# A change to a kernel

A Trainium2 kernel in raw Bass. Each change is traced through the code before it is run; then its result is given, and at the end why.

## The inputs

From the reference program:

~~~python
kernel_name = 'mk_lm_tower_d1_tok_ids4096_r4_dd9431'
~~~

The reference program's inputs, by name, type and shape:

~~~text
x: int32 [2, 2048]
L0_tok_W: float32 [1024, 4100]
L0_tok_b: float32 [1024]
L0_attn_w_qkv: float32 [1536, 1024]
L0_attn_b_qkv: float32 [1536]
L0_attn_w_o: float32 [1024, 1024]
L0_attn_b_o: float32 [1024]
L0_ffn_W_base: float32 [1024, 1024]
L0_ffn_b_base: float32 [1024]
L0_ffn_enc0: float32 [32, 1024]
L0_ffn_enc1: float32 [8, 1024]
L0_ffn_coefs0: float32 [3, 1024, 32]
L0_ffn_coefs1: float32 [3, 1024, 8]
L0_ffn_mask0: bool [3, 1024, 32]
L0_ffn_mask1: bool [3, 1024, 8]
~~~

## The kernel

This version passes the check below. Parts that the changes do not touch are left out, as marked.

~~~python
from contextlib import ExitStack
import numpy as np
import concourse.bass as bass
from concourse import mybir
P = 128
F32 = mybir.dt.float32
F32R = mybir.dt.float32r
BF16 = mybir.dt.bfloat16
I32 = mybir.dt.int32
U8 = mybir.dt.uint8
ALU = mybir.AluOpType
ACT = mybir.ActivationFunctionType
AX = mybir.AxisListType.X
BATCH, SEQ, D, VOCAB, ORDER = 2, 2048, 1024, 1024, 4
HEADS, KV_HEADS, HD = 32, 8, 32
GROUP = HEADS // KV_HEADS
Q_DIM, KV_DIM = HEADS * HD, KV_HEADS * HD
QKV_DIM = Q_DIM + 2 * KV_DIM
EPS = 1e-5
R0, R1, E = 32, 8, 3
R = R0 + R1
SCALING = 16.0 / 32.0
DC = D // P
TOKENS = BATCH * SEQ
CT = 512
CHUNKS = TOKENS // CT
TPC = CT // P
QK_TILES = (Q_DIM + KV_DIM) // P
# ... lines 29 to 36 stand in the diff
GROUPS = ALL_HEADS // GROUP
MASKED = -1e30
K_ROWS, M_ROW = 96, 96
class Steps:
    def __init__(self, eng, sem, base):
        self.eng, self.sem, self.at = eng, sem, base
    def do(self, ins):
        self.at = self.at + 1
        ins.then_inc(self.sem, 1)
        self.eng.wait_ge(self.sem, self.at)
def pass_waits(eng, passed):
    eng.sem_inc(passed, 1)
def part_a(nc, x_ctx, tables, tok_b, w_qkv_t, b_qk, b_v, rope, h_dram, q_hi, q_lo, k_hi, k_lo, v_dram, ident_in):
    with ExitStack() as ctx:
        sb = lambda n, s, d: ctx.enter_context(nc.sbuf_tensor(n, s, d))
        sem = lambda n: ctx.enter_context(nc.semaphore(n))
        w_hi = sb("w_hi", [P, DC, QKV_DIM], F32R)
# ... lines 54 to 73 stand in the diff
        std = sb("std", [P, 1], F32)
# ... lines 75 to 81 stand in the diff
        v_ps = ctx.enter_context(nc.psum_tensor("v_ps", [P, 2, 512], F32))
# ... lines 83 to 91 stand in the diff
        qk_ready, qf_done = sem("qk_ready"), sem("qf_done")
        rot_step, rot_done = sem("rot_step"), sem("rot_done")
        rhi_done, rlo_done = sem("rhi_done"), sem("rlo_done")
        rot_stored = [sem(f"rot_stored{s}") for s in range(2)]
# ... lines 96 to 108 stand in the diff
            sp.dma_start(bv[:], b_v.rearrange("(a d) -> a d", a=1).broadcast_to([P, KV_DIM])).then_inc(consts, 16)
            for c in range(DC):
                if c >= W_SLOTS:
                    sp.wait_ge(w_lo_done, c - W_SLOTS + 1)
                sp.dma_start(w_in[c % W_SLOTS], w_qkv_t[c * P:(c + 1) * P, :]).then_inc(w_loaded[c % W_SLOTS], 16)
# ... lines 114 to 184 stand in the diff
            act.wait_ge(consts, 64)
            def deviation(m, t):
                act.wait_ge(var_ready, m * TPC + t + 1)
# ... lines 188 to 237 stand in the diff
                                        ALU.subtract).then_inc(w_lo_done, 1)
            dve.wait_ge(consts, 64)
            LN_STEPS, ROT_STEPS = 4, 3
# ... lines 241 to 247 stand in the diff
                step.do(nc.vector.bn_stats(stats[:, 0, :], h[:, 0:512]))
                step.do(nc.vector.bn_stats(stats[:, 1, :], h[:, 512:1024]))
                pass_waits(dve, dve_passed)
# ... lines 251 to 261 stand in the diff
                sl = slice(t * P, (t + 1) * P)
                nc.vector.tensor_tensor(x_lo[:, :, sl], tr_ps[:, t % 2], x_hi[:, :, sl].bitcast(F32),
                                        ALU.subtract).then_inc(x_lo_done, 1)
            swap = [i ^ 1 for i in range(32)]
            def rotate(n, f):
# ... lines 267 to 273 stand in the diff
                step.do(nc.vector.stream_shuffle(qsw[:, s, :], qf[:, s, :], swap))
                step.do(nc.vector.tensor_tensor(qsw[:, s, :], qsw[:, s, :], tab[:, 1, :], ALU.mult))
                step.do(nc.vector.tensor_tensor(qrot[:, s, :], qf[:, s, :], tab[:, 0, :], ALU.mult))
                nc.vector.tensor_tensor(qrot[:, s, :], qrot[:, s, :], qsw[:, s, :], ALU.add).then_inc(rot_done, 1)
            def rot_low(n, f):
                dve.wait_ge(rhi_done, n * QK_TILES + f + 1)
                nc.vector.tensor_tensor(rot_lo[:, f % 2, :], qrot[:, f % 2, :], rot_hi[:, f % 2, :].bitcast(F32),
# ... lines 281 to 352 stand in the diff
    return [(c, kc, t, h) for c in range(QC) for kc in range(c + 1) for t in range(TPC) for h in range(GROUP)]
QW = CT // 2
QH = SEQ // QW
STEPS, MAXES = score_steps(), max_units()
NS, NM = len(STEPS), len(MAXES)
FIRST_OF = [min(s for s, (c, _) in enumerate(STEPS) if c == k) for k in range(QH)]
LAST_OF = [max(s for s, (c, _) in enumerate(STEPS) if c == k) for k in range(QH)]
LAST_OF_ROWS = [LAST_OF[2 * k + 1] for k in range(QC)]
FIRST_OF_ROWS = [FIRST_OF[2 * k] for k in range(QC)]
K_LAST = [max(s for s, (_, i) in enumerate(STEPS) if i // 2 == k) for k in range(QC)]
K_FIRST = [min(s for s, (_, i) in enumerate(STEPS) if i // 2 == k) for k in range(QC)]
SLOTS, SUM_SLOTS = 8, 4
SCORE_SLOTS, MAX_BANKS = 2, 3
LAG = 3
LEAD, FIRST_LEAD = 18, 12
TURN_AFTER = 5
def max_entries():
    ends = [max(n for n, u in enumerate(MAXES) if u[0] == c) for c in range(QC)]
    entries = []
    for n in range(NM):
        for c in range(QC - 1):
# ... lines 374 to 376 left out
    return entries + [(NS - 1, "turn", QC - 1)]
ENTRIES = max_entries()
NE = len(ENTRIES)
AT_STEP = [[n for n, e in enumerate(ENTRIES) if e[0] == k] for k in range(NS)]
TURN_OF = [[n for n, e in enumerate(ENTRIES) if e[1:] == ("turn", c)][0] for c in range(QC)]
K_MAX_LAST = [max(n for n, e in enumerate(ENTRIES) if e[1] == "max" and MAXES[e[2]][1] == k) for k in range(QC)]
LAST_MAX = [max(n for n, u in enumerate(MAXES) if u[0] == c) for c in range(QC)]
def entries_in(s, first, last):
    lead = lambda k: min(FIRST_LEAD + k + k // 3, k + LEAD) if first else k + LEAD
    return [(k // NS, n) for k in range(lead(s), lead(s + 1)) if k < NS or not last for n in AT_STEP[k % NS]]
def part_b(nc, q_hi, q_lo, k_hi, k_lo, v_dram, o_dram, den_dram, ident_in, mask_qk, mask_kq):
    with ExitStack() as ctx:
        sb = lambda n, s, d: ctx.enter_context(nc.sbuf_tensor(n, s, d))
        sem = lambda n: ctx.enter_context(nc.semaphore(n))
        qs = [sb(f"qs{c}", [P, GROUP, CT], F32R) for c in range(QC)]
        k_max = sb("k_max", [P, SEQ], F32R)
        k_score = sb("k_score", [P, SEQ], F32R)
        vs = sb("vs", [P, QT, HD], F32)
        ones = sb("ones", [P, HD], F32)
# ... lines 396 to 398 left out
        mpart = sb("mpart", [P, GROUP * TPC, QC], F32)
# ... lines 400 to 402 left out
        ident = sb("ident_b", [P, P], F32)
# ... lines 404 to 407 left out
        mx_ps = ctx.enter_context(nc.psum_tensor("mx_ps", [P, MAX_BANKS, CT], F32))
        od_ps = ctx.enter_context(nc.psum_tensor("od_ps", [P, 2, QW], F32))
        q_loaded = [sem(f"q_loaded{c}") for c in range(QC)]
        k_max_loaded = [sem(f"k_max_loaded{c}") for c in range(QC)]
        k_score_loaded = [sem(f"k_score_loaded{c}") for c in range(QC)]
        v_loaded = [sem(f"v_loaded{c}") for c in range(QC)]
# ... lines 414 to 417 left out
        sum_done, batch_done = sem("sum_done"), sem("batch_done")
        od_copied = sem("od_copied")
        stored = [sem(f"stored{s}") for s in range(2)]
        LOAD, STORE = 3 * 16, 2 * 16
        block = ctx.enter_context(nc.Block())
        def groups(group):
            for g in range(GROUPS):
                group(g, g == 0, g == GROUPS - 1)
        @block.sync
        def _(sp):
            def load_q(g, c):
                for r, q in enumerate((q_hi, q_hi, q_lo)):
                    rows = q[g * P:(g + 1) * P, c * CT:(c + 1) * CT]
                    sp.dma_start(qs[c][r * HD:(r + 1) * HD].bitcast(F32), rows.rearrange("(h d) t -> d h t", d=HD)
                                 ).then_inc(q_loaded[c], 16)
            def load_k(dst, g, c, loaded):
                for r, k in enumerate((k_hi, k_lo, k_hi)):
# ... lines 435 to 442 stand in the diff
                             ).then_inc(stored[c % 2], 16)
                sp.dma_start(den_dram[g * GROUP:(g + 1) * GROUP, c * QW:(c + 1) * QW], od_sb[0:P:HD, c % 2, 1, :]
                             ).then_inc(stored[c % 2], 16)
            def send_rows(g, c):
                sp.wait_ge(m_hi_done, g * QC + c + 1)
                for r, m in enumerate((m_hi, m_lo)):
                    if r == 1:
                        sp.wait_ge(max_done, g * NE + TURN_OF[c] + 1)
                    sp.dma_start(qs[c][M_ROW + r:M_ROW + r + 1].bitcast(F32).rearrange("a h (t p) -> a (h t) p", p=P),
                                 m[:].bitcast(F32)).then_inc(m_rows, 16)
            def group(g, first, last):
                def after_scores(s):
                    sp.wait_ge(st_ready, 2 * (g * NS + s + 1))
                def next_q(c):
                    if not last:
                        after_scores(LAST_OF_ROWS[c])
                        load_q(g + 1, c)
                def next_k_max(c):
                    if not last:
                        sp.wait_ge(max_ready, g * NE + K_MAX_LAST[c] + 1)
                        load_k(k_max, g + 1, c, k_max_loaded)
                def next_k_score(c):
                    if not last:
                        after_scores(K_LAST[c])
                        load_k(k_score, g + 1, c, k_score_loaded)
                def next_v(c):
                    if not last:
# ... lines 470 to 472 left out
                if not first:
# ... lines 474 to 487 left out
                if not last:
                    send_rows(g + 1, 0)
                store(g, 5)
                if not last:
# ... lines 492 to 506 left out
            sp.dma_start(ident[:], ident_in).then_inc(consts, 16)
# ... lines 508 to 517 left out
            for s in range(2):
                sp.wait_ge(stored[s], STORE * GROUPS * QH // 2)
        @block.gpsimd
        def _(pool):
            pool.wait_ge(consts, 80)
            nc.gpsimd.tensor_copy(masks[:], consts_in[:]).then_inc(consts_done, 1)
            def pair_sum(g, s):
                c, i = STEPS[s]
                n, lo = g * NS + s, P if i == c else 0
# ... lines 527 to 530 left out
                nc.gpsimd.tensor_tensor(sums[:, n % SUM_SLOTS, :, lo:QW], a, b, ALU.add).then_inc(sum_done, 1)
# ... lines 532 to 535 left out
        def _(act):
            def exps(g, s, half):
                c, i = STEPS[s]
                n, lo = g * NS + s, P if i == c and half == 1 else 0
# ... lines 540 to 542 left out
                nc.scalar.activation(probs[:, n % SLOTS, half, :, lo:QW], st_ps[:, half, :, lo:QW], ACT.Exp,
                                     scale=float(HD) ** -0.5).then_inc(exp_done, 1)
# ... lines 545 to 559 left out
        def _(dve):
            nc.vector.memset(k_score[M_ROW:P, :].bitcast(F32), 1.0).then_inc(ones_done, 1)
            nc.vector.memset(ones[:], 1.0).then_inc(ones_done, 1)
            def row_max(g, n, unit):
# ... lines 564 to 566 left out
                if unit - 1 in LAST_MAX or (unit == 0 and g > 0):
                    dve.wait_ge(max_all, g * QC + c)
# ... lines 569 to 573 left out
            def maxima_rows(g, n, c):
# ... lines 575 to 577 left out
                if g * QC + c > 0:
                    dve.wait_ge(m_rows, 32 * (g * QC + c))
                nc.vector.tensor_scalar(m_hi[:], mt_ps, -1.0, None, ALU.mult).then_inc(m_hi_done, 1)
                dve.wait_ge(m_hi_done, g * QC + c + 1)
                nc.vector.scalar_tensor_tensor(m_lo[:], mt_ps, -1.0, m_hi[:].bitcast(F32),
                                               ALU.mult, ALU.subtract).then_inc(max_done, 1)
# ... lines 584 to 598 left out
        def _(pe):
            pe.wait_ge(consts_done, 1)
            pe.wait_ge(ones_done, 2)
            def row_scores(g, e, unit):
# ... lines 603 to 610 left out
                mm = nc.tensor.matmul(out, qs[c][0:K_ROWS, h, t * P:(t + 1) * P],
                                      k_max[0:K_ROWS, kc * CT:kc * CT + w], start=True, stop=not diagonal)
                if diagonal:
                    mm = nc.tensor.matmul(out[:, w - P:w], ident_m, mqk, start=False, stop=True)
                mm.then_inc(max_ready, 1)
            def turn(g, e, c):
                pe.wait_ge(max_all, g * QC + c + 1)
                nc.tensor.transpose(mx_ps[0:GROUP * TPC, e % MAX_BANKS, 0:P], mcol[:], ident[:]).then_inc(max_ready, 1)
# ... lines 619 to 627 left out
            def scores(g, s, half):
                c, i = STEPS[s]
                n, kt, diagonal = g * NS + s, 2 * i + half, i == c
                lo = P if diagonal and half == 1 else 0
                if s in FIRST_OF_ROWS and half == 0:
                    pe.wait_ge(m_rows, 32 * (g * QC + FIRST_OF_ROWS.index(s) + 1))
# ... lines 634 to 637 left out
                at = c % 2 * QW
                for h in range(0, GROUP, 2):
                    out = st_ps[:, half, h:h + 2, :]
                    mm = nc.tensor.matmul(out[:, :, lo:QW], k_score[0:M_ROW + 2, kt * P:(kt + 1) * P],
                                          qs[c // 2][0:M_ROW + 2, h:h + 2, at + lo:at + QW], start=True,
                                          stop=not diagonal)
                    if diagonal:
                        mm = nc.tensor.matmul(out[:, :, lo:lo + P], ident_m, mkq, start=False, stop=True)
                mm.then_inc(st_ready, 1)
            def values(g, s):
                c, i = STEPS[s]
                n = g * NS + s
                if s in K_FIRST:
                    pe.wait_ge(v_loaded[i // 2], 16 * (g + 1))
                if s in FIRST_OF and g * QH + c > 0:
                    pe.wait_ge(od_copied, g * QH + c)
                for k in range(2):
                    lo = P if i == c and k == 1 else 0
                    for h in range(GROUP):
                        nc.tensor.matmul(od_ps[h * HD:(h + 1) * HD, 0, lo:QW], vs[:, 2 * i + k, :],
                                         probs[:, n % SLOTS, k, h, lo:QW], start=s in FIRST_OF and k == 0, stop=False)
            def denominators(g, s):
                c, i = STEPS[s]
                n, lo = g * NS + s, P if i == c else 0
# ... lines 662 to 666 left out
                for h in range(GROUP):
                    mm = nc.tensor.matmul(od_ps[h * HD:(h + 1) * HD, 1, lo:QW], ones[:],
                                          sums[:, n % SUM_SLOTS, h, lo:QW], start=False, stop=s in LAST_OF)
                mm.then_inc(batch_done, 1)
# ... lines 671 to 689 left out
            for s in range(NS - LAG, NS):
                pe.wait_ge(exp_done, 2 * ((GROUPS - 1) * NS + s + 1))
                batch(GROUPS - 1, s)
def part_c(nc, o_dram, den_dram, recip_dram, h_dram, w_o_t, b_o, w_base_t, b_base, enc, coefs, mask,
           fourier_t, ident_in, out):
    with ExitStack() as ctx:
        sb = lambda n, s, d: ctx.enter_context(nc.sbuf_tensor(n, s, d))
        sem = lambda n: ctx.enter_context(nc.semaphore(n))
        w_hi = sb("wc_hi", [P, 2, DC, D], F32R)
        w_lo = sb("wc_lo", [P, 2, DC, D], F32R)
# ... lines 700 to 703 left out
        xn = sb("xn_c", [P, D], F32)
        a_hi, a_lo = sb("a_hi", [P, DC, P], F32R), sb("a_lo", [P, DC, P], F32R)
        x_hi, x_lo = sb("xc_hi", [P, DC, P], F32R), sb("xc_lo", [P, DC, P], F32R)
        bo, bb = sb("bo", [P, D], F32), sb("bb", [P, D], F32)
        ident = sb("ident_c", [P, P], F32)
        stats, mv = sb("stats_c", [P, 2, 6], F32), sb("mv_c", [P, 2], F32)
        var, std, rstd = sb("var_c", [P, 1], F32), sb("std_c", [P, 1], F32), sb("rstd_c", [P, 1], F32)
# ... lines 711 to 721 left out
        t2_ps = ctx.enter_context(nc.psum_tensor("t2_ps", [P, DC, P], F32))
        o_ps = ctx.enter_context(nc.psum_tensor("oc_ps", [P, D], F32))
# ... lines 724 to 730 left out
        w_hi_done, w_lo_done = sem("wc_hi_done"), sem("wc_lo_done")
# ... lines 732 to 737 left out
        xn_ready, t2_ready = sem("xn_ready_c"), sem("t2_ready")
        x_hi_done, x_lo_done, f_ready = sem("xc_hi_done"), sem("xc_lo_done"), sem("f_ready")
        out_done, dve_passed = sem("out_done"), sem("dve_passed_c")
        out_stored = [sem(f"out_stored{s}") for s in range(2)]
        EMPTY = 16
# ... lines 743 to 755 left out
        def _(sp):
            for e in range(E):
                for dst, src in ((cf, coefs), (mk8[:], mask)):
                    sp.dma_start(dst[:, :, e], src[e].rearrange("(c p) r -> p c r", p=P)).then_inc(coefs_in, 16)
# ... lines 760 to 763 left out
            def load_w(n):
                if n >= 3:
                    sp.wait_ge(w_lo_done, n - 2)
# ... lines 767 to 775 left out
            sp.dma_start(ident[:], ident_in).then_inc(consts, 16)
            for dst, b in ((bo, b_o), (bb, b_base)):
                sp.dma_start(dst[:], b.rearrange("(a d) -> a d", a=1).broadcast_to([P, D])).then_inc(consts, 16)
# ... lines 779 to 784 left out
            def load_h(t, s):
                sp.dma_start(h_in[:, s, :], h_dram[bass.ds(t * P, P), :]).then_inc(h_loaded[s], 16)
            def load_o(t, s):
# ... lines 788 to 790 left out
                by_head = part.rearrange("(c j) t -> j c t", j=P // HD)
# ... lines 792 to 802 left out
            sp.wait_ge(w_lo_done, NW)
            load_h(1, 1)
            def tile(t, s, first, last):
# ... lines 806 to 811 left out
                sp.dma_start(out[bass.ds(t * P, P), :], h1[:, s, :]).then_inc(out_stored[s], 16)
# ... lines 813 to 817 left out
            for s in range(2):
                sp.wait_ge(out_stored[s], EMPTY + 16 * TILES // 2)
        @block.gpsimd
        def _(pool):
            pool.wait_ge(consts, 64)
            def tile(t, s, first, last):
                pool.wait_ge(h_loaded[s], 16 * loads_of(t, s))
                nc.gpsimd.tensor_tensor(h_in[:, s, :], h_in[:, s, :], bo[:], ALU.add).then_inc(hb_done, 1)
                pool.wait_ge(xn_ready, t + 1)
                nc.gpsimd.tensor_tensor(h1[:, s, :], h1[:, s, :], bb[:], ALU.add).then_inc(h1b_done, 1)
            tiles(pool, tile)
        @block.scalar
        def _(act):
            for s in range(2):
                act.sem_inc(out_stored[s], EMPTY)
            for c in range(NW):
# ... lines 834 to 838 left out
                nc.scalar.copy(w_hi[:, l, k, :], w_in[c % 3]).then_inc(w_hi_done, 1)
# ... lines 840 to 844 left out
            def tile(t, s, first, last):
# ... lines 846 to 850 left out
                nc.scalar.copy(x_hi[:], t2_ps[:]).then_inc(x_hi_done, 1)
# ... lines 852 to 854 left out
        def _(dve):
            dve.sem_inc(out_done, ONE)
# ... lines 857 to 864 left out
            def w_low(c):
                dve.wait_ge(w_hi_done, c + 1)
                nc.vector.tensor_tensor(w_lo[:, c // DC, c % DC, :], w_in[c % 3],
                                        w_hi[:, c // DC, c % DC, :].bitcast(F32), ALU.subtract).then_inc(w_lo_done, 1)
# ... lines 869 to 871 left out
            nc.vector.tensor_scalar(tw, o_ps[0:R, :], SCALING, None, ALU.mult).then_inc(tw_done, 1)
            for c in range(DC + 1):
                if c < DC:
# ... lines 875 to 877 left out
                    nc.vector.tensor_tensor(w_in[n % 3], w_in[n % 3], delta_ps[c % 2], ALU.add).then_inc(wsum_done, 1)
# ... lines 879 to 881 left out
            def attended(t, s, first):
# ... lines 883 to 885 left out
                nc.vector.tensor_tensor(a_f[:], o_in[:, s, 0], o_in[:, s, 2], ALU.mult).then_inc(a_ready, 1)
# ... lines 887 to 889 left out
            def finish(t, s):
                dve.wait_ge(f_ready, t + 1)
                dve.wait_ge(h1b_done, t + 1)
                nc.vector.tensor_tensor(h1[:, s, :], f_ps[:], h1[:, s, :], ALU.add).then_inc(out_done, 1)
            def tile(t, s, first, last):
                dve.wait_ge(o_ready, t + 1)
                dve.wait_ge(hb_done, t + 1)
                dve.wait_ge(out_stored[s], EMPTY + 16 * (loads_of(t, s) - 1))
                nc.vector.tensor_tensor(h1[:, s, :], o_ps[:], h_in[:, s, :], ALU.add).then_inc(h1_done, 1)
# ... lines 899 to 902 left out
                pass_waits(dve, dve_passed)
                st.do(nc.vector.bn_aggr(mv[:], stats[:].rearrange("p a s -> p (a s)")))
                nc.vector.tensor_scalar(var[:], mv[:, 1:2], EPS, None, ALU.add).then_inc(var_ready, 1)
# ... lines 906 to 909 left out
                nc.vector.tensor_scalar(xn[:], h1[:, s, :], mv[:, 0:1], rstd[:], ALU.subtract,
                                        ALU.mult).then_inc(xn_ready, 1)
# ... lines 912 to 914 left out
                if not first:
                    finish(t - 1, 1 - s)
                dve.wait_ge(x_hi_done, t + 1)
                nc.vector.tensor_tensor(x_lo[:], t2_ps[:], x_hi[:].bitcast(F32), ALU.subtract).then_inc(x_lo_done, 1)
# ... lines 919 to 921 left out
            finish(TILES - 1, 1)
        @block.tensor
        def _(pe):
            pe.wait_ge(prep, 4)
            for c in range(DC):
                pe.wait_ge(four_in[c % 3], 16 * (c // 3 + 1))
                for n in range(2):
                    mm = nc.tensor.matmul(o_ps[0:R, n * 512:(n + 1) * 512], wr[:, c, :],
                                          four[c % 3][:, n * 512:(n + 1) * 512], start=(c == 0), stop=(c == DC - 1))
                mm.then_inc(tw_ps_done, 1)
            pe.wait_ge(tw_done, 1)
            pe.wait_ge(consts, 64)
            for c in range(DC):
                if c >= 2:
                    pe.wait_ge(wsum_done, c - 1)
                for n in range(2):
                    mm = nc.tensor.matmul(delta_ps[c % 2][:, n * 512:(n + 1) * 512], enc_sb[:, c * P:(c + 1) * P],
                                          tw[:, n * 512:(n + 1) * 512], start=True, stop=True)
                mm.then_inc(delta_ready, 1)
            pe.wait_ge(w_lo_done, NW)
            def turn_x(t, first):
                pe.wait_ge(xn_ready, t + 1)
                if not first:
                    pe.wait_ge(x_lo_done, t)
                for c in range(DC):
                    mm = nc.tensor.transpose(t2_ps[:, c, :], xn[:, c * P:(c + 1) * P], ident[:])
                mm.then_inc(t2_ready, 1)
            def product(out_ps, x, l, done):
                for c in range(DC):
                    for k, (a, b) in enumerate(((0, 0), (0, 1), (1, 0))):
                        for n in range(2):
                            mm = nc.tensor.matmul(out_ps[:, n * 512:(n + 1) * 512], x[a][:, c, :],
                                                  (w_hi, w_lo)[b][:, l, c, n * 512:(n + 1) * 512],
                                                  start=(c == 0 and k == 0), stop=(c == DC - 1 and k == 2))
                mm.then_inc(done, 1)
            def last_layer(t):
                pe.wait_ge(x_lo_done, t + 1)
                pe.wait_ge(out_done, t + ONE)
                product(f_ps, (x_hi, x_lo), 1, f_ready)
            def tile(t, s, first, last):
                pe.wait_ge(a_lo_done, t + 1)
                if not first:
                    pe.wait_ge(h1_done, t)
                product(o_ps, (a_hi, a_lo), 0, o_ready)
                if not first:
                    last_layer(t - 1)
                turn_x(t, first)
            tiles(pe, tile)
            last_layer(TILES - 1)
def build(nc, x_ctx, t0, t1, t2, t3, tok_b, w_qkv_t, b_qk, b_v, w_o_t, b_o, w_base_t, b_base, enc, coefs, mask,
          rope, fourier_t, ident, mask_qk, mask_kq, out):
    scratch = lambda n, s, d: nc.dram_tensor(n, s, d, kind="Internal").ap()
    h_dram = scratch("h_scratch", [TOKENS, D], F32)
    q_hi = scratch("q_hi_scratch", [BATCH * Q_DIM, SEQ], F32)
# ... lines 976 to 982 stand in the diff
    part_a(nc, x_ctx, (t0, t1, t2, t3), tok_b, w_qkv_t, b_qk, b_v, rope, h_dram, q_hi, q_lo, k_hi, k_lo, v_dram, ident)
    part_b(nc, q_hi, q_lo, k_hi, k_lo, v_dram, o_dram, den_dram, ident, mask_qk, mask_kq)
    part_c(nc, o_dram, den_dram, recip_dram, h_dram, w_o_t, b_o, w_base_t, b_base, enc, coefs, mask,
           fourier_t, ident, out)
def rope_table():
    inv = (1.0 / np.float32(10000.0) ** (np.arange(0, HD, 2, dtype=np.float32) / np.float32(HD))).astype(np.float32)
    ang = np.arange(SEQ, dtype=np.float32)[:, None] * inv[None, :]
    cos, sin = np.cos(ang).T, np.sin(ang).T
    cos = np.repeat(cos, 2, axis=0)
    sin = np.stack([-sin, sin], axis=1).reshape(HD, SEQ)
    tab = np.tile(np.stack([cos, sin], axis=1), (P // HD, 1, 1))
    tab = tab.reshape(P, 2, QC, CT).transpose(2, 0, 1, 3)
    return np.ascontiguousarray(np.concatenate([tab] * BATCH)).astype(np.float32)
def fourier_matrix_t():
    n = D
    o = np.arange(n)
# ... lines 999 to 1006 left out
def kernel(**inputs):
# ... lines 1008 to 1011 left out
    ctx = [np.concatenate([np.full((BATCH, s), VOCAB, x.dtype), x[:, :SEQ - s]], axis=1) for s in (3, 2, 1, 0)]
    ctx = np.stack(ctx, axis=-1).reshape(CHUNKS, TPC, P, ORDER).transpose(2, 0, 1, 3).reshape(P, CHUNKS, TPC * ORDER)
    tok = a["L0_tok_W"].T.reshape(ORDER, VOCAB + 1, VOCAB)
    b_qkv = a["L0_attn_b_qkv"]
    order = np.arange(P)
    arrays = {"x_ctx": ctx}
    arrays.update({f"tok_table{k}": tok[k] for k in range(ORDER)})
    arrays.update({
        "tok_b": a["L0_tok_b"],
        "w_qkv_t": a["L0_attn_w_qkv"].T,
        "b_qk": b_qkv[:Q_DIM + KV_DIM].reshape(QK_TILES, P).T,
        "b_v": b_qkv[Q_DIM + KV_DIM:],
# ... lines 1024 to 1027 left out
        "enc": np.concatenate([a["L0_ffn_enc0"], a["L0_ffn_enc1"]], axis=0),
        "coefs": np.concatenate([a["L0_ffn_coefs0"], a["L0_ffn_coefs1"]], axis=2),
        "mask": np.concatenate([a["L0_ffn_mask0"], a["L0_ffn_mask1"]], axis=2),
        "rope": rope_table(),
        "fourier_t": fourier_matrix_t(),
        "ident": np.eye(P, dtype=np.float32),
# ... lines 1034 to 1046 left out
~~~

## The check

Each version is built for the chip and then run in the instruction-level simulator with its race detector on. The run must end, and the outputs must be finite and agree with the reference within bounds. A version can fail by a data race, a semaphore race, a deadlock, NaN or inf, wrong values, a read of memory that it has not written, or a refusal by the build. The simulator fills memory that was never written with NaN and refuses most reads of bytes that still belong to an earlier tile. The race detector takes semaphore waits and drains, with what follows from them, as order. Queue order serves between TensorE's matmuls and transposes, except in the row-tile case below; on another engine it does not order a compute instruction's write after an earlier compute instruction's read, whatever the distance. It also counts as data races, when nothing orders them, two engines on one PSUM bank and 32-partition quadrant, reads included; two matmuls from different row tiles of one tiling mode into one bank and quadrant; and two Pool instructions in which different Q7 cores both read or both write the same 16 partitions, the cores being counted from each operand's start partition. A wait on an engine's compute instruction covers its earlier compute instructions. Most reads of SBUF or PSUM bytes last written under another tensor's name are refused, padding included.

## Change 1, to the kernel above

~~~diff
--- before.py
+++ after.py
@@ -29,8 +29,7 @@
 Q_TILES = Q_DIM // P
 TILES = TOKENS // P
 W_SLOTS = 4
-V_SLOTS = 4
-NORM_BEHIND = (3, 5, 7, 8)
+NORM_AT, TURN_AT = (1, 3, 5, 7), (5, 7)
 QT = SEQ // P
 QC = SEQ // CT
 ALL_HEADS = BATCH * HEADS
@@ -54,20 +53,18 @@
         w_lo = sb("w_lo", [P, DC, QKV_DIM], F32R)
         x_hi = sb("x_hi", [P, DC, CT], F32R)
         x_lo = sb("x_lo", [P, DC, CT], F32R)
-        hbuf = sb("hbuf", [P, TPC, D], F32)
-        xn = sb("xn", [P, TPC, D], F32)
+        hbuf = sb("hbuf", [P, 2, TPC, D], F32)
         tab = sb("tab", [P, 2, CT], F32)
         rotation = sb("rotation", [P, 6, CT], F32)
         qf, qsw, qrot = (rotation[:, 2 * k:2 * k + 2, :] for k in range(3))
         rot_hi = sb("rot_hi", [P, 2, CT], F32R)
         rot_lo = sb("rot_lo", [P, 2, CT], F32R)
-        vt = sb("vt", [P, V_SLOTS, KV_HEADS, HD], F32)
+        vt = sb("vt", [P, TPC, KV_DIM], F32)
         tokb = sb("tokb", [P, D], F32)
         bqk = sb("bqk", [P, QK_TILES], F32)
         bv = sb("bv", [P, KV_DIM], F32)
         ident = sb("ident", [P, P], F32)
-        idx_all = sb("idx_all", [P, CHUNKS, TPC * ORDER], I32)
-        idx = sb("idx", [P, TPC * ORDER], I32)
+        idx = sb("idx_all", [P, CHUNKS, TPC * ORDER], I32)
         stats = sb("stats", [P, 2, 6], F32)
         mv = sb("mv", [P, 2], F32)
         var = sb("var", [P, 1], F32)
@@ -75,7 +72,7 @@
         rstd = sb("rstd", [P, 2], F32)
         shift = sb("shift", [P, 2], F32)
         w_in = [buf[:, s * QKV_DIM:(s + 1) * QKV_DIM]
-                for buf in (xn[:].rearrange("p t d -> p (t d)"), rotation[:].rearrange("p s t -> p (s t)"))
+                for buf in (hbuf[:, 1].rearrange("p t d -> p (t d)"), rotation[:].rearrange("p s t -> p (s t)"))
                 for s in range(W_SLOTS // 2)]
         tr_ps = ctx.enter_context(nc.psum_tensor("tr_ps", [P, 2, DC, P], F32))
         qk_ps = ctx.enter_context(nc.psum_tensor("qk_ps", [P, 2, CT], F32))
@@ -83,9 +80,9 @@
         consts = sem("consts")
         w_loaded = [sem(f"w_loaded{s}") for s in range(W_SLOTS)]
         w_hi_done, w_lo_done = sem("w_hi_done"), sem("w_lo_done")
-        idx_loaded, idx_copied = sem("idx_loaded"), sem("idx_copied")
+        idx_loaded = sem("idx_loaded")
         gathered = [sem(f"gathered{t}") for t in range(TPC)]
-        h_ready, h_stored = sem("h_ready"), sem("h_stored")
+        h_ready, h_stored = sem("h_ready"), [sem(f"h_stored{t}") for t in range(TPC)]
         ln_step, var_ready, std_ready = sem("ln_step"), sem("var_ready"), sem("std_ready")
         norm_ready, xn_ready, tr_ready = sem("norm_ready"), sem("xn_ready"), sem("tr_ready")
         x_hi_done, x_lo_done = sem("x_hi_done"), sem("x_lo_done")
@@ -96,13 +93,12 @@
         tab_loaded = sem("tab_loaded")
         dve_passed, pool_passed = sem("dve_passed"), sem("pool_passed")
         v_ready, v_done = sem("v_ready"), sem("v_done")
-        v_stored = [sem(f"v_stored{s}") for s in range(V_SLOTS)]
-        EMPTY = 16
-        AHEAD = 2
+        v_stored = [sem(f"v_stored{t}") for t in range(TPC)]
         block = ctx.enter_context(nc.Block())
+        LAST = CHUNKS - 1
         @block.sync
         def _(sp):
-            sp.dma_start(idx_all[:], x_ctx).then_inc(idx_loaded, 16)
+            sp.dma_start(idx[:], x_ctx).then_inc(idx_loaded, 16)
             sp.dma_start(ident[:], ident_in).then_inc(consts, 16)
             sp.dma_start(tokb[:], tok_b.rearrange("(a d) -> a d", a=1).broadcast_to([P, D])).then_inc(consts, 16)
             sp.dma_start(bqk[:], b_qk).then_inc(consts, 16)
@@ -114,71 +110,65 @@
             sp.dma_start(tab[:], rope[0]).then_inc(tab_loaded, 16)
             def store_h(m, t):
                 sp.wait_ge(h_ready, m * TPC + t + 1)
-                sp.dma_start(h_dram[bass.ds(m * CT + t * P, P), :], hbuf[:, t, :]).then_inc(h_stored, 16)
+                sp.dma_start(h_dram[m * CT + t * P:m * CT + (t + 1) * P, :], hbuf[:, m % 2, t, :]
+                             ).then_inc(h_stored[t], 16)
             def store_rotated(n, f):
                 sp.wait_ge(rlo_done, n * QK_TILES + f + 1)
-                hi, lo, row = (q_hi, q_lo, f * P) if f < Q_TILES else (k_hi, k_lo, (f - Q_TILES) * P)
-                at = (slice(None), bass.ds((n % QC) * CT, CT))
+                b, cols = n // QC, slice((n % QC) * CT, (n % QC + 1) * CT)
+                hi, lo, row = (q_hi, q_lo, b * Q_DIM + f * P) if f < Q_TILES else \
+                    (k_hi, k_lo, b * KV_DIM + (f - Q_TILES) * P)
                 for dst, src in ((hi, rot_hi), (lo, rot_lo)):
-                    dst_rows = dst[bass.ds((n // QC) * (Q_DIM if f < Q_TILES else KV_DIM) + row, P), :]
-                    sp.dma_start(dst_rows[at], src[:, f % 2, :].bitcast(F32)).then_inc(rot_stored[f % 2], 16)
-            def chunk(n, last):
-                for f in range(QK_TILES):
-                    if not last and f in NORM_BEHIND:
-                        store_h(n + 1, NORM_BEHIND.index(f))
-                    store_rotated(n, f)
-                if not last:
-                    sp.wait_ge(rot_done, (n + 1) * QK_TILES + AHEAD)
-                    sp.dma_start(tab[:], rope[n + 1]).then_inc(tab_loaded, 16)
-                for t in range(TPC):
-                    sp.wait_ge(v_done, n * TPC + t + 1 + AHEAD)
-                    to = v_dram[bass.ds((n // QC) * KV_HEADS, KV_HEADS), :, bass.ds((n % QC) * TPC + t, 1), :]
-                    sp.dma_start(to.rearrange("g p a w -> p g (a w)"),
-                                 vt[:, t, :, :]).then_inc(v_stored[t], 16)
+                    sp.dma_start(dst[row:row + P, cols], src[:, f % 2, :].bitcast(F32)).then_inc(rot_stored[f % 2], 16)
+            def store_v(n, t):
+                sp.wait_ge(v_done, n * TPC + t + 1)
+                sp.dma_start(v_dram[n // QC, :, (n % QC) * TPC + t, :], vt[:, t, :]).then_inc(v_stored[t], 16)
             for t in range(TPC):
                 store_h(0, t)
-            with sp.Fori(0, CHUNKS - 1) as n:
-                chunk(n, False)
-            chunk(CHUNKS - 1, True)
-            sp.wait_ge(h_stored, 16 * TILES)
+            for n in range(CHUNKS):
+                for t in range(2):
+                    store_v(n, t)
+                for f in range(QK_TILES):
+                    if n < LAST and f in NORM_AT:
+                        store_h(n + 1, NORM_AT.index(f))
+                    store_rotated(n, f)
+                if n < LAST:
+                    sp.wait_ge(rot_done, (n + 1) * QK_TILES)
+                    sp.dma_start(tab[:], rope[n + 1]).then_inc(tab_loaded, 16)
+                for t in range(2, TPC):
+                    store_v(n, t)
+            for t in range(TPC):
+                sp.wait_ge(h_stored[t], 16 * CHUNKS)
+                sp.wait_ge(v_stored[t], 16 * CHUNKS)
             for s in range(2):
-                sp.wait_ge(rot_stored[s], EMPTY + 16 * CHUNKS * QK_TILES)
-            for s in range(V_SLOTS):
-                sp.wait_ge(v_stored[s], EMPTY + 16 * CHUNKS * TPC // V_SLOTS)
+                sp.wait_ge(rot_stored[s], 16 * CHUNKS * QK_TILES)
         @block.gpsimd
         def _(pool):
             pool.wait_ge(idx_loaded, 16)
-            def gather(m, first):
-                nc.gpsimd.tensor_copy(idx[:], idx_all[:, m, :] if first else
-                                      idx_all[:, bass.ds(m, 1), :].rearrange("p a k -> p (a k)")
-                                      ).then_inc(idx_copied, 1)
-                pool.wait_ge(idx_copied, m + 1)
-                if not first:
-                    pool.wait_ge(h_stored, 16 * TPC * m)
+            def gather(m, t, k):
+                if k == 0 and m == 1:
+                    pool.wait_ge(tr_ready, t + 1)
+                if k == 0 and m >= 2:
+                    pool.wait_ge(h_stored[t], 16 * (m - 1))
+                    pool.wait_ge(tr_ready, (m - 2) * TPC + t + 1)
+                if m + k > 0:
+                    pool.wait_ge(gathered[t], 16 * (m * ORDER + k))
+                pass_waits(pool, pool_passed)
+                j = t * ORDER + k
+                nc.gpsimd.indirect_dma_start(
+                    hbuf[:, m % 2, t, :], None, tables[k], bass.IndirectOffsetOnAxis(ap=idx[:, m, j:j + 1], axis=0),
+                    compute_op=ALU.bypass if k == 0 else ALU.add).then_inc(gathered[t], 16)
+            for pair in ((0, 1), (2, 3)):
+                for k in range(ORDER):
+                    for t in pair:
+                        gather(0, t, k)
+            for m in range(1, CHUNKS):
                 for k in range(ORDER):
                     for t in range(TPC):
-                        if k == 0 and not first:
-                            pool.wait_ge(xn_ready, m * TPC - TPC + t + 1)
-                        if k > 0:
-                            pool.wait_ge(gathered[t], 16 * (m * ORDER + k))
-                        pass_waits(pool, pool_passed)
-                        j = t * ORDER + k
-                        nc.gpsimd.indirect_dma_start(
-                            hbuf[:, t, :], None, tables[k],
-                            bass.IndirectOffsetOnAxis(ap=idx[:, j:j + 1], axis=0),
-                            compute_op=ALU.bypass if k == 0 else ALU.add).then_inc(gathered[t], 16)
-                for t in range(TPC):
-                    pool.wait_ge(gathered[t], 16 * (m + 1) * ORDER)
-            gather(0, True)
-            with pool.Fori(1, CHUNKS) as m:
-                gather(m, False)
+                        gather(m, t, k)
+            for t in range(TPC):
+                pool.wait_ge(gathered[t], 16 * CHUNKS * ORDER)
         @block.scalar
         def _(act):
-            act.sem_inc(qf_done, AHEAD)
-            for s in range(2):
-                act.sem_inc(rot_stored[s], EMPTY)
-            for s in range(V_SLOTS):
-                act.sem_inc(v_stored[s], EMPTY)
             for c in range(DC):
                 act.wait_ge(w_loaded[c % W_SLOTS], 16 * (c // W_SLOTS + 1))
                 nc.scalar.copy(w_hi[:, c, :], w_in[c % W_SLOTS]).then_inc(w_hi_done, 1)
@@ -188,50 +178,58 @@
                 nc.scalar.activation(std[:], var[:], ACT.Sqrt).then_inc(std_ready, 1)
             def normalise(m, t):
                 act.wait_ge(norm_ready, m * TPC + t + 1)
-                if not (isinstance(m, int) and m == 0):
-                    act.wait_ge(tr_ready, m * TPC - TPC + t + 1)
-                nc.scalar.activation(xn[:, t, :], hbuf[:, t, :], ACT.Identity, scale=rstd[:, t % 2:t % 2 + 1],
-                                     bias=shift[:, t % 2:t % 2 + 1]).then_inc(xn_ready, 1)
+                if m == 0:
+                    act.wait_ge(w_lo_done, DC)
+                else:
+                    act.wait_ge(h_stored[t], 16 * (m + 1))
+                nc.scalar.activation(hbuf[:, max(m, 1) % 2, t, :], hbuf[:, m % 2, t, :], ACT.Identity,
+                                     scale=rstd[:, t % 2:t % 2 + 1], bias=shift[:, t % 2:t % 2 + 1]
+                                     ).then_inc(xn_ready, 1)
             def x_high(m, t):
-                if not (isinstance(m, int) and m == 0):
-                    act.wait_ge(v_ready, m * TPC - TPC + t + 1)
+                if m > 0 and t < 2:
+                    act.wait_ge(qk_ready, m * QK_TILES)
+                if m > 0 and t >= 2:
+                    act.wait_ge(v_ready, (m - 1) * TPC + t + 1)
                 act.wait_ge(tr_ready, m * TPC + t + 1)
                 nc.scalar.copy(x_hi[:, :, t * P:(t + 1) * P], tr_ps[:, t % 2]).then_inc(x_hi_done, 1)
             def add_bias(n, f):
-                act.wait_ge(qk_ready, n * QK_TILES + f + 1)
-                act.wait_ge(rot_done, n * QK_TILES + f + 1)
+                at = n * QK_TILES + f
+                act.wait_ge(qk_ready, at + 1)
+                if at >= 2:
+                    act.wait_ge(rot_done, at - 1)
                 nc.scalar.activation(qf[:, f % 2, :], qk_ps[:, f % 2, :], ACT.Identity,
                                      bias=bqk[:, f:f + 1]).then_inc(qf_done, 1)
             def rot_high(n, f):
-                act.wait_ge(rot_done, n * QK_TILES + f + 1 + AHEAD)
-                act.wait_ge(rot_stored[f % 2], EMPTY + 32 * (n * (QK_TILES // 2) + f // 2))
+                at = n * QK_TILES + f
+                act.wait_ge(rot_done, at + 1)
+                if at >= 2:
+                    act.wait_ge(rot_stored[f % 2], 32 * (at // 2))
                 nc.scalar.copy(rot_hi[:, f % 2, :], qrot[:, f % 2, :]).then_inc(rhi_done, 1)
-            def chunk(n, last):
+            for t in range(0, TPC, 2):
+                for k in range(2):
+                    deviation(0, t + k)
+                    normalise(0, t + k)
+                for k in range(2):
+                    x_high(0, t + k)
+            for n in range(CHUNKS):
                 for f in range(QK_TILES):
+                    if f == QK_TILES - 1 and n < LAST:
+                        x_high(n + 1, 0)
+                        x_high(n + 1, 1)
                     add_bias(n, f)
                     if f >= 1:
                         rot_high(n, f - 1)
-                    if not last and f - 1 in NORM_BEHIND:
-                        normalise(n + 1, NORM_BEHIND.index(f - 1))
-                    if not last and f in NORM_BEHIND:
-                        deviation(n + 1, NORM_BEHIND.index(f))
-                for t in range(TPC):
-                    if not last:
-                        x_high(n + 1, t)
-                    if t == 0:
-                        rot_high(n, QK_TILES - 1)
-            for t in range(TPC):
-                deviation(0, t)
-                normalise(0, t)
-            for t in range(TPC):
-                x_high(0, t)
-            with act.Fori(0, CHUNKS - 1) as n:
-                chunk(n, False)
-            chunk(CHUNKS - 1, True)
+                    if n < LAST and f - 1 in NORM_AT:
+                        normalise(n + 1, NORM_AT.index(f - 1))
+                    if n < LAST and f in NORM_AT:
+                        deviation(n + 1, NORM_AT.index(f))
+                if n < LAST:
+                    x_high(n + 1, 2)
+                rot_high(n, QK_TILES - 1)
+                if n < LAST:
+                    x_high(n + 1, 3)
         @block.vector
         def _(dve):
-            dve.sem_inc(rot_done, AHEAD)
-            dve.sem_inc(v_done, AHEAD)
             for c in range(DC):
                 dve.wait_ge(w_hi_done, c + 1)
                 nc.vector.tensor_tensor(w_lo[:, c, :], w_in[c % W_SLOTS], w_hi[:, c, :].bitcast(F32),
@@ -241,7 +239,7 @@
             def layer_norm(m, t):
                 at = m * TPC + t
                 step = Steps(dve, ln_step, at * LN_STEPS)
-                h = hbuf[:, t, :]
+                h = hbuf[:, m % 2, t, :]
                 dve.wait_ge(gathered[t], 16 * ORDER * (m + 1))
                 nc.vector.tensor_tensor(h, h, tokb[:], ALU.add).then_inc(h_ready, 1)
                 dve.wait_ge(h_ready, at + 1)
@@ -251,11 +249,11 @@
                 step.do(nc.vector.bn_aggr(mv[:], stats[:].rearrange("p a s -> p (a s)")))
                 nc.vector.tensor_scalar(var[:], mv[:, 1:2], EPS, None, ALU.add).then_inc(var_ready, 1)
                 dve.wait_ge(std_ready, at + 1)
-                if not (isinstance(m, int) and m == 0 and t < 2):
+                if at >= 2:
                     dve.wait_ge(xn_ready, at - 1)
                 step.do(nc.vector.reciprocal(rstd[:, t % 2:t % 2 + 1], std[:]))
                 nc.vector.tensor_scalar(shift[:, t % 2:t % 2 + 1], mv[:, 0:1], rstd[:, t % 2:t % 2 + 1], -1.0,
-                                               ALU.mult, ALU.mult).then_inc(norm_ready, 1)
+                                        ALU.mult, ALU.mult).then_inc(norm_ready, 1)
                 dve.wait_ge(norm_ready, at + 1)
             def x_low(m, t):
                 dve.wait_ge(x_hi_done, m * TPC + t + 1)
@@ -267,7 +265,7 @@
                 at = n * QK_TILES + f
                 step = Steps(dve, rot_step, at * ROT_STEPS)
                 s = f % 2
-                dve.wait_ge(qf_done, at + 1 + AHEAD)
+                dve.wait_ge(qf_done, at + 1)
                 if f == 0:
                     dve.wait_ge(tab_loaded, 16 * (n + 1))
                 pass_waits(dve, dve_passed)
@@ -281,72 +279,89 @@
                                         ALU.subtract).then_inc(rlo_done, 1)
             def values(n, t):
                 dve.wait_ge(v_ready, n * TPC + t + 1)
-                dve.wait_ge(v_stored[t], EMPTY + 16 * n)
-                by_head = lambda a: a.rearrange("p (h w) -> p h w", w=HD)
-                nc.vector.tensor_tensor(vt[:, t], by_head(v_ps[:, t % 2, 0:KV_DIM]), by_head(bv[:]), ALU.add
-                                        ).then_inc(v_done, 1)
-            def chunk(n, last):
+                if n > 0:
+                    dve.wait_ge(v_stored[t], 16 * n)
+                nc.vector.tensor_tensor(vt[:, t], v_ps[:, t % 2, 0:KV_DIM], bv[:], ALU.add).then_inc(v_done, 1)
+            for t in range(0, TPC, 2):
+                layer_norm(0, t)
+                layer_norm(0, t + 1)
+                x_low(0, t)
+                x_low(0, t + 1)
+            for n in range(CHUNKS):
+                values(n, 0)
+                values(n, 1)
                 for f in range(QK_TILES):
+                    if f == QK_TILES - 1 and n < LAST:
+                        x_low(n + 1, 0)
+                        x_low(n + 1, 1)
                     rotate(n, f)
                     if f >= 1:
                         rot_low(n, f - 1)
-                    if f in NORM_BEHIND and not last:
-                        layer_norm(n + 1, NORM_BEHIND.index(f))
-                for t in range(TPC):
-                    values(n, t)
-                    if not last:
-                        x_low(n + 1, t)
-                    if t == 0:
-                        rot_low(n, QK_TILES - 1)
-            for t in range(TPC):
-                layer_norm(0, t)
-            for t in range(TPC):
-                x_low(0, t)
-            with dve.Fori(0, CHUNKS - 1) as n:
-                chunk(n, False)
-            chunk(CHUNKS - 1, True)
+                    if n < LAST and f in NORM_AT:
+                        layer_norm(n + 1, NORM_AT.index(f))
+                values(n, 2)
+                if n < LAST:
+                    x_low(n + 1, 2)
+                rot_low(n, QK_TILES - 1)
+                values(n, 3)
+                if n < LAST:
+                    x_low(n + 1, 3)
         @block.tensor
         def _(pe):
             pe.wait_ge(consts, 64)
-            pe.wait_ge(w_lo_done, DC)
             def transpose(m, t):
                 at = m * TPC + t
                 pe.wait_ge(xn_ready, at + 1)
-                if not (isinstance(m, int) and m == 0 and t < 2):
+                if at >= 2:
                     pe.wait_ge(x_lo_done, at - 1)
                 for c in range(DC):
-                    mm = nc.tensor.transpose(tr_ps[:, t % 2, c, :], xn[:, t, c * P:(c + 1) * P], ident[:])
+                    mm = nc.tensor.transpose(tr_ps[:, t % 2, c, :], hbuf[:, max(m, 1) % 2, t, c * P:(c + 1) * P],
+                                             ident[:])
                 mm.then_inc(tr_ready, 1)
-            def chunk(n, last):
-                pe.wait_ge(x_lo_done, (n + 1) * TPC)
+            def queries_keys(n, f):
+                at = n * QK_TILES + f
+                if f == 0:
+                    pe.wait_ge(x_lo_done, (n + 1) * TPC)
+                if at >= 2:
+                    pe.wait_ge(qf_done, at - 1)
+                for c in range(DC):
+                    w = (w_hi[:, c, f * P:(f + 1) * P], w_lo[:, c, f * P:(f + 1) * P])
+                    x = (x_hi[:, c, :], x_lo[:, c, :])
+                    for k, (a, b) in enumerate(((0, 0), (0, 1), (1, 0))):
+                        mm = nc.tensor.matmul(qk_ps[:, f % 2, :], w[a], x[b], start=(c == 0 and k == 0),
+                                              stop=(c == DC - 1 and k == 2))
+                mm.then_inc(qk_ready, 1)
+            def values(n, t):
+                at = n * TPC + t
+                pe.wait_ge(x_lo_done, at + 1)
+                if at >= 2:
+                    pe.wait_ge(v_done, at - 1)
+                for c in range(DC):
+                    w = (w_hi[:, c, Q_DIM + KV_DIM:], w_lo[:, c, Q_DIM + KV_DIM:])
+                    x = (x_hi[:, c, t * P:(t + 1) * P], x_lo[:, c, t * P:(t + 1) * P])
+                    for k, (a, b) in enumerate(((0, 0), (1, 0), (0, 1))):
+                        mm = nc.tensor.matmul(v_ps[:, t % 2, 0:KV_DIM], x[b], w[a], start=(c == 0 and k == 0),
+                                              stop=(c == DC - 1 and k == 2))
+                mm.then_inc(v_ready, 1)
+            transpose(0, 0)
+            transpose(0, 1)
+            pe.wait_ge(w_lo_done, DC)
+            values(0, 0)
+            values(0, 1)
+            transpose(0, 2)
+            transpose(0, 3)
+            for n in range(CHUNKS):
+                if n > 0:
+                    values(n, 0)
+                    values(n, 1)
                 for f in range(QK_TILES):
-                    pe.wait_ge(qf_done, n * QK_TILES + f + 1)
-                    for c in range(DC):
-                        w = (w_hi[:, c, f * P:(f + 1) * P], w_lo[:, c, f * P:(f + 1) * P])
-                        x = (x_hi[:, c, :], x_lo[:, c, :])
-                        for k, (a, b) in enumerate(((0, 0), (0, 1), (1, 0))):
-                            mm = nc.tensor.matmul(qk_ps[:, f % 2, :], w[a], x[b], start=(c == 0 and k == 0),
-                                                  stop=(c == DC - 1 and k == 2))
-                    mm.then_inc(qk_ready, 1)
-                if not last:
-                    transpose(n + 1, 0)
-                    transpose(n + 1, 1)
-                for t in range(TPC):
-                    pe.wait_ge(v_done, n * TPC + t + 1)
-                    for c in range(DC):
-                        w = (w_hi[:, c, Q_DIM + KV_DIM:], w_lo[:, c, Q_DIM + KV_DIM:])
-                        x = (x_hi[:, c, t * P:(t + 1) * P], x_lo[:, c, t * P:(t + 1) * P])
-                        for k, (a, b) in enumerate(((0, 0), (1, 0), (0, 1))):
-                            mm = nc.tensor.matmul(v_ps[:, t % 2, 0:KV_DIM], x[b], w[a], start=(c == 0 and k == 0),
-                                                  stop=(c == DC - 1 and k == 2))
-                    mm.then_inc(v_ready, 1)
-                    if not last and 0 < t < TPC - 1:
-                        transpose(n + 1, t + 1)
-            for t in range(TPC):
-                transpose(0, t)
-            with pe.Fori(0, CHUNKS - 1) as n:
-                chunk(n, False)
-            chunk(CHUNKS - 1, True)
+                    queries_keys(n, f)
+                    if n < LAST and f in TURN_AT:
+                        transpose(n + 1, TURN_AT.index(f))
+                for t in range(2, TPC):
+                    values(n, t)
+                    if n < LAST:
+                        transpose(n + 1, t)
 def score_steps():
     return [(c, i) for c in range(QH) for i in [c] + list(range(c))]
 def max_units():
@@ -435,8 +450,9 @@
                     sp.dma_start(dst[r * HD:(r + 1) * HD, c * CT:(c + 1) * CT].bitcast(F32),
                                  k[g * HD:(g + 1) * HD, c * CT:(c + 1) * CT]).then_inc(loaded[c], 16)
             def load_v(g, c):
-                sp.dma_start(vs[:, c * TPC:(c + 1) * TPC, :], v_dram[g, :, c * TPC:(c + 1) * TPC, :]
-                             ).then_inc(v_loaded[c], 16)
+                b, h = g // KV_HEADS, g % KV_HEADS
+                sp.dma_start(vs[:, c * TPC:(c + 1) * TPC, :],
+                             v_dram[b, :, c * TPC:(c + 1) * TPC, h * HD:(h + 1) * HD]).then_inc(v_loaded[c], 16)
             def store(g, c):
                 sp.wait_ge(od_copied, g * QH + c + 1)
                 sp.dma_start(o_dram[g * P:(g + 1) * P, c * QW:(c + 1) * QW], od_sb[:, c % 2, 0, :]
@@ -976,7 +992,7 @@
     q_lo = scratch("q_lo_scratch", [BATCH * Q_DIM, SEQ], F32)
     k_hi = scratch("k_hi_scratch", [BATCH * KV_DIM, SEQ], F32)
     k_lo = scratch("k_lo_scratch", [BATCH * KV_DIM, SEQ], F32)
-    v_dram = scratch("v_scratch", [GROUPS, P, QT, HD], F32)
+    v_dram = scratch("v_scratch", [BATCH, P, QT, KV_DIM], F32)
     o_dram = scratch("o_scratch", [BATCH * Q_DIM, SEQ], F32)
     den_dram = scratch("den_scratch", [ALL_HEADS, SEQ], F32)
     recip_dram = scratch("recip_scratch", [ALL_HEADS, SEQ], F32)
~~~

### Trace

1. Hunks in diff order.
   - Constants: `NORM_AT`, `TURN_AT` replace `NORM_BEHIND`.
   - Buffers: `xn` goes, `hbuf` becomes [P,2,4,1024], `vt` is [P,4,256], and `idx` is the whole table. `w_in` slots 0-1 move into `hbuf[:, 1]`.
   - Semaphores: `idx_copied` goes; `h_stored` and `v_stored` become lists per t; the AHEAD/EMPTY credits go.
   - SP: unrolled stores, new order. Pool: gathers into `hbuf[:, m % 2, t]`.
   - ACT, DVE, PE: loops unrolled, values 0-1 ahead of the queries, `x_high` 0-1 moved to f=9.
   - Part B: `load_v` and `v_dram` take the layout [BATCH,P,QT,256].

2. Space and names. `hbuf` is 32768 B, the same as the old `hbuf` plus `xn`; `vt` stays 4096 B; one 64 B index tile goes. A `hbuf[:, 1]` row has 4096 floats, and two slots of 1536 use 3072. Does the normalised tile hit weights in use? `normalise(0, t)` has `act.wait_ge(w_lo_done, DC)`, and each DVE subtract waited for ACT's copy, so the weight reads are finished. The tensor name remains `hbuf`.

3. V layout. `store_v` writes [128,256] into `v_dram[n // QC, :, (n % QC) * TPC + t, :]`. For n=5, t=2 that is batch 1, tile 6. `load_v` for g=9 reads b=1, h=1, columns 32:64, shape [128,4,32], which matches `vs`. PE's `v_ps` columns are head-major, so the values agree.

4. Prologue. DVE runs layer_norm 0, 1; ACT normalises 0, 1 and PE transposes both. ACT's `x_high` needs tr_ready 1 and 2, then `x_low` gives x_lo_done 1, 2. PE's values(0,0) and (0,1) need 1 and 2, and transposes 2 and 3 need x_lo_done 1 and 2. ACT and DVE meanwhile do tiles 2 and 3. Nothing circular here.

5. Middle trip, QK_TILES=10, n=1.
   - PE `queries_keys` f=9 has at=19 and needs qf_done 18, given by f=7 of this chunk. ACT has issued f=8 before `x_high(2, 0)`, which waits qk_ready 20. PE can reach that.
   - transpose(2,0) follows f=5 and needs xn_ready 9 from ACT's f=2; transpose(2,1) follows f=7 and needs 10 from ACT's f=4.
   - ACT f=8 `normalise(2, 3)` needs h_stored[3] of 48. SP issues that store before `store_rotated(1, 7)`, after the f=6 store, whose rot_low DVE does just before layer_norm(2,3).
   - `rot_high(1, 9)` follows x_high(2,2), which needs v_ready 7 and tr_ready 11. PE gives both from values(1,2) and transpose(2,2), the latter needing x_lo_done 9.
   - SP's tab load needs rot_done 20, ahead of the v stores it does not depend on.

   Last trip n=7 drops the next-chunk calls on every engine. No cycle appears.

6. x_hi overwrites. `x_high(m, t<2)` waits for all of the previous chunk's query matmuls, and values 0-1 stand before those on PE. t=2, 3 wait v_ready 4(m-1)+t+1, which also comes after the queries. DVE's old `x_hi` reads are covered, because query f=0 waited x_lo_done (n+1)*4. `x_lo` writes inherit the same order through x_hi_done.

7. Rotation slots without credits. `add_bias` at=2 waits rot_done 1 and so frees slot 0. `rotate` at=2 waits qf_done 3, which inherits that rot_done and orders `qsw` reuse. `qrot` reuse follows rot_low of at-2, which waited rhi_done; the shuffle's step wait covers DVE's own earlier read. `rot_high` at=2 waits rot_stored[0] of 32; the only earlier stores on that semaphore are the two of at=0, and at=2 cannot be stored before this instruction. The end count is 1280 each: 8*5*32. All agree.

8. PSUM. `tr_ps` slots are reused after x_lo_done at-1, `qk_ps` after qf_done at-1, `v_ps` after v_done at-1. Each slot holds whole banks, 4+2+2 in total. No shared bank is left unordered.

9. `hbuf` reuse. Chunk 0 goes raw in half 0, normalised in half 1; later chunks normalise in place. gather(1,t) waits tr_ready t+1: chunk 0's transpose is finished. gather(2,t) overwrites chunk 0's raw tile and needs the DMA `store_h(0, t)` finished; its line is `pool.wait_ge(h_stored[t], 16 * (m - 1))`, a wait for 16. gather(3,t) waits 32 and tr_ready 4+t+1.

10. Can only store 0 supply that 16? SP's second store on h_stored[t] is `store_h(1, t)`, gated by h_ready 4+t+1. Going back: the DVE add waits gathered[t] 128; the gather of chunk 1 waits tr_ready t+1 and earlier gathers; that transpose waits xn_ready; `normalise(0, t)` waits norm_ready and w_lo_done only, since its m == 0 branch skips h_stored. SP's own waits between the two stores are on v_done and rlo_done, which inherit nothing from h_stored. So `store_h(0, 0)` and `store_h(1, 0)` may both be in flight on h_stored[0].

11. Does queue order rescue it? The Trainium skill's DMA page says completion is not FIFO per issuing engine, that an intermediate count from two DMAs in flight on one semaphore does not show which bytes have landed, and asks for one semaphore per in-flight slot. Store 1's increments can therefore satisfy Pool's wait for 16 while store 0 is still reading `hbuf[:, 0, 0]`. Pool's arrival at gather(2,t) does not hold store 1 back: that store needs only gather(1,t). The removed code had Pool wait 16 * TPC * m before the next chunk, with only those stores issued.

12. Later chunks. Is the same true for stores 1 and 2? `normalise(1, t)` waits h_stored[t] 32, both stores complete. layer_norm(1,3) waited xn_ready 6 before DVE can raise h_ready 9, covering tile (1,0); the later tiles are covered likewise by layer_norm(2,t-1). From m=1 on stores are ordered, so an exposed wait can only be at m=2.

13. Gather chains and V stores. gathered[t] is awaited at every k, so one increment is outstanding. v_stored[t] 16n is awaited before DVE rewrites `vt[:, t]`, so the next store waits too. SP's final waits use full totals.

14. Weighing. Shapes, space, progress and values trace clean. The one fault is the m=2 wait on h_stored[0] for 16, which increments of two unordered DMAs can meet. In usual timing store 0 ends long before, so numbers would be right; the detector is expected to report a semaphore race. The doubt is whether it counts two same-queue DMA increments as unordered. A data race on `hbuf[:, 0, t]` is the consequence and ranks second.

Verdict before the run: it fails with a semaphore race (chance of passing: 30 in 100).

### Result

The version failed with a semaphore race.

~~~text
SemaphoreRace: SP (I-86) increments semaphore 113:h_stored0 from 16 to 32 and is not ordered after Pool (I-627)'s wait for it >= 16, which can be met by SP (I-71) (incremented it to 16) and also by this update: on hardware the wait may pass after either.
~~~

## Trying a fix

Steps 10 and 11 found it. Pool (I-627) is `gather(2, 0)` waiting `h_stored0` >= 16, SP (I-71) is `store_h(0, 0)` and SP (I-86) is `store_h(1, 0)`, raising 16 to 32. A repair can order the second store after the first one's increment.

~~~diff
--- before.py
+++ after.py
@@ -111,4 +111,6 @@
             def store_h(m, t):
                 sp.wait_ge(h_ready, m * TPC + t + 1)
+                if m > 0:
+                    sp.wait_ge(h_stored[t], 16 * m)
                 sp.dma_start(h_dram[m * CT + t * P:m * CT + (t + 1) * P, :], hbuf[:, m % 2, t, :]
                              ).then_inc(h_stored[t], 16)
~~~

SP issues store m only after all m earlier stores on `h_stored[t]` are complete, so its increments follow those that Pool's wait counted. Only issued stores are awaited, so no cycle is added, and totals stay the same. The later waits for 32 and more gain the same direct order. The remaining risk is a second fault hidden in the unrolled schedule or the new V layout; recounting the slots and the other DMA semaphores finds none. Chance of passing: 87 in 100.

The patched version passed the check.

The run confirms that ordering each store after the previous one on `h_stored[t]` ends the report, with no second fault behind it; the patched version was not run on a chip. This cures the fault. The new wait is redundant from m=2 on, where the order already held. It gives up the overlap of stores 0 and 1 of t=0, and holds SP's later stores behind it. Pool's wait could instead ask for `16 * m`, the total of the stores issued by then, since the next store on that semaphore needs the gather behind the wait; that variant was not run.

## Why change 1 failed

A wait must not be open to a later increment that is ordered neither after the wait nor after the increments it counted. Before the change, Pool waited `16 * TPC * m` before gathering chunk m, the total of all stores issued so far, and chunk m's stores depended on those gathers.

A chip is exposed too: the Trainium skill's DMA page says that two DMAs in flight on one semaphore can fill a count before the first has finished. The gather could then overwrite `hbuf[:, 0, 0]` while store 0 reads it; not run, and it needs a very late store 0.

The trace in hindsight. The forecast before the run was right, and steps 10 and 11 decided it. One supporting statement in step 10 is false: SP's waits "are on v_done and rlo_done, which inherit nothing from h_stored". `h_ready` waits stand there too, and `store_rotated(0, 2)`, ahead of `store_h(1, 1)`, waits `rlo_done` 3. That goes back through `rot_high(0, 2)` to `normalise(1, 0)`, hence `h_stored[0]` at 32. What holds is that no wait before `store_h(1, 0)` inherits `store_h(0, 0)`, so the finding stands for t=0. The result settles step 14's doubt: two same-queue DMA increments count as unordered. It names `h_stored0` only. Step 14's second-ranked fault, the data race on `hbuf[:, 0, t]`, is not reported for the patched version.

To carry over. When waits are moved or removed so that a DMA-counted buffer becomes double-buffered, check for each awaited count that the next DMA on that semaphore is ordered after the wait itself or after completion of the DMAs that the wait counts; either one is enough. Look hardest at the first chunk, where a special branch may skip the wait that orders the later ones.
